# Graph network layers: edge messages, segment sums, normalized MLP, final LayerNorm

A Trainium2 kernel in raw Bass, and a series of changes to it. Each change is traced through the code, then its result is given.

Node rows plus `be` are kept in the DRAM `table`, and for each layer GPSIMD gathers 128 edge rows per tile, up to 32 tiles per block, in quads of up to four. VectorE forms each message as a maximum against `We_ps` times the negated edge weight, and TensorE sums messages per destination with one-hot matmuls into two 64-row windows of `pair_ps`, then shifts them into node blocks in `uT_ps`. ScalarE copies results out of PSUM, VectorE gathers batch statistics on `hT`, and a second matmul pass with `W2_sb` gives the next node features or, in the last layer, the rows for LayerNorm. A flag computed from `bad` selects this windowed branch or a slower one that accepts any destination order. Counting semaphores order all engines and DMAs, with thresholds computed from the layer and block index.

## The inputs

The reference program's inputs, by name, type and shape:

~~~text
x: float32 [1250, 512]
src: int32 [40000]
dst: int32 [40000]
edge_weight1: float32 [40000, 1]
L0_gnn_eps: float32 [4]
L0_gnn_We: float32 [4, 1, 512]
L0_gnn_be: float32 [4, 512]
L0_gnn_W1: float32 [4, 512, 512]
L0_gnn_b1: float32 [4, 512]
L0_gnn_gamma: float32 [4, 512]
L0_gnn_beta: float32 [4, 512]
L0_gnn_W2: float32 [4, 512, 512]
L0_gnn_b2: float32 [4, 512]
~~~

## The kernel

This version passes the check below.

~~~python
import concourse.bass as bass
from concourse import mybir
from contextlib import ExitStack
def gnn_layers(nc, x_pad, src_t, dst_t, w_t, We, be, W1, W2, b2, vectors, eps, out):
    fp32 = mybir.dt.float32
    bf16 = mybir.dt.bfloat16
    i32 = mybir.dt.int32
    ALU = mybir.AluOpType
    ACT = mybir.ActivationFunctionType
    P = 128
    L, D, _ = W1.shape
    C = D // P
    N = out.shape[0]
    BLOCKS = x_pad.shape[0] // P
    T_PAD = src_t.shape[1]
    EDGES = 32 * N
    WIN, RUN, MARGIN = 64, 8, 16
    PAIR = 2 * RUN
    STEP = 2 * PAIR
    T = -(-EDGES // P)
    LAST = T - (BLOCKS - 1) * STEP
    assert T_PAD == BLOCKS * STEP and STEP * P == P * EDGES // N
    QUADS = STEP // 4
    EPS = 1e-05
    TAIL = N - (BLOCKS - 1) * P + MARGIN
    GUARD = 2 * P
    PLACED = WIN + 2 * MARGIN
    table = nc.dram_tensor("node_table", (N, D), fp32, kind="Internal").ap()
    def quads_of(pairs, last_split=RUN):
        quads = []
        for pair, (tiles, split) in enumerate(zip(pairs, (RUN, last_split))):
            for n in range(0, len(tiles), 4):
                quads.append([(4 * len(quads) + k, pair * PAIR + j, int(j >= split))
                              for k, j in enumerate(tiles[n:n + 4])])
        return quads
    alternating = [k // 2 + RUN * (k % 2) for k in range(PAIR)]
    FULL = quads_of([alternating, alternating])
    SHORT = LAST - PAIR
    SPLIT = (SHORT + 1) // 2
    short = [k // 2 + SPLIT * (k % 2) for k in range(SHORT)]
    FINAL = quads_of([alternating, short], SPLIT)
    FQ = len(FINAL)
    def tiles_of(quads, h):
        tiles = [t for q in quads[4 * h:4 * h + 4] for t in q]
        windows = [[t for t in tiles if t[2] == win] for win in (0, 1)]
        return tiles, [w[0] for w in windows], [w[-1] for w in windows]
    ctx = ExitStack()
    with ctx:
        def sb(name, shape, dt=fp32):
            return ctx.enter_context(nc.sbuf_tensor(name, shape, dt))
        def sem(name):
            return ctx.enter_context(nc.semaphore(name))
        rows = sb("rows", [P, STEP, D])
        onehot = sb("onehot", [P, 2, PAIR, WIN])
        x_now = sb("x_now", [P, BLOCKS, D])
        x_in = sb("x_in", [P, BLOCKS, D])
        hT = sb("hT", [P, C, GUARD - MARGIN + BLOCKS * P])
        W1_sb = sb("W1_sb", [P, C, D])
        W2_sb = sb("W2_sb", [P, C, D])
        b2_bc = sb("b2_bc", [P, D])
        be_bc = sb("be_bc", [P, D])
        We_bc = sb("We_bc", [P, D])
        pair_sb = sb("pair_sb", [P, 2, D])
        carry = sb("carry", [P, D])
        u = sb("u", [P, D])
        uT = sb("uT", [P, C, P])
        src_all = sb("src_all", [P, T_PAD], i32)
        dst_all = sb("dst_all", [P, T_PAD], i32)
        w_all = sb("w_all", [P, T_PAD])
        rest = sb("rest", [P, T_PAD])
        w_parts = sb("w_parts", [P, T_PAD + STEP, 3], bf16)
        w_parts_cur = sb("w_parts_cur", [P, STEP, 3], bf16)
        onehot_bf = sb("onehot_bf", [P, 2, PAIR, WIN], bf16)
        negw_all = sb("negw_all", [P, T_PAD])
        row_all = sb("row_all", [P, T_PAD])
        local_all = sb("local_all", [P, T_PAD])
        starts = sb("starts", [P, T_PAD])
        outside = sb("outside", [P, T_PAD])
        src_cur = sb("src_cur", [P, STEP], i32)
        negw_cur = sb("negw_cur", [P, STEP])
        cols = sb("cols", [P, 2 * P])
        part = sb("part", [P, 1])
        upper = sb("upper", [P, 1])
        target = sb("target", [P, 1])
        ident = sb("ident", [P, P])
        place = sb("place", [P, 2 * P])
        ones = sb("ones", [P, P])
        node = sb("node", [P, BLOCKS])
        mask = sb("mask", [P, BLOCKS])
        mask_lo = sb("mask_lo", [P, BLOCKS])
        bad = sb("bad", [P, 1])
        ok = sb("ok", [P, 1])
        flag = sb("flag", [1, 1], i32)
        pair_w = sb("pair_w", [P, 2, BLOCKS + 1, 3])
        w_sum = sb("w_sum", [P, BLOCKS])
        w_sum_cur = sb("w_sum_cur", [P, 1])
        vec = sb("vec", [P, 3, C])
        eps_cur = sb("eps_cur", [P, 1])
        eps1 = sb("eps1", [P, 1])
        stats = sb("stats", [P, C, BLOCKS + 2, 6])
        mv = sb("mv", [P, C, 2])
        eps_col = sb("eps_col", [P, 1])
        std = sb("std", [P, C])
        rstd = sb("rstd", [P, C])
        bn_scale = sb("bn_scale", [P, C])
        bn_shift = sb("bn_shift", [P, C])
        bn_bias = sb("bn_bias", [P, C])
        ln_stats = sb("ln_stats", [P, BLOCKS, 6])
        ln_mv = sb("ln_mv", [P, BLOCKS, 2])
        ln_std = sb("ln_std", [P, BLOCKS])
        ln_rstd = sb("ln_rstd", [P, BLOCKS])
        src_one = sb("src_one", [P, 1], i32)
        negw_one = sb("negw_one", [P, 1])
        row_one = sb("row_one", [P, 1])
        onehot_block = sb("onehot_block", [P, P])
        def pb(name, shape):
            return ctx.enter_context(nc.psum_tensor(name, shape, fp32))
        We_ps = pb("We_ps", [P, D])
        pair_ps = [pb(f"pair_ps{h}", [P, D]) for h in range(2)]
        uT_ps = pb("uT_ps", [P, C, P])
        h_ps = pb("h_ps", [P, C, P])
        y_ps = [pb(f"y_ps{b}", [P, D]) for b in range(3)]
        x_loaded = [sem(f"x_loaded{k}") for k in range(BLOCKS // 2)]
        dst_loaded = sem("dst_loaded")
        w_loaded = sem("w_loaded")
        src_loaded = sem("src_loaded")
        be_loaded = sem("be_loaded")
        We_loaded = sem("We_loaded")
        iotas = sem("iotas")
        prep = sem("prep")
        masks_ready = sem("masks_ready")
        w_cols_ready = [sem(f"w_cols_ready{h}") for h in range(2)]
        w_onehot_ready = [sem(f"w_onehot_ready{h}") for h in range(2)]
        w_summed = [sem(f"w_summed{h}") for h in range(2)]
        w_cleared = sem("w_cleared")
        w_parts_ready = sem("w_parts_ready")
        w_copied = sem("w_copied")
        bad_counted = sem("bad_counted")
        bad_summed = sem("bad_summed")
        w_placed = sem("w_placed")
        w_sum_ready = sem("w_sum_ready")
        x_copied = sem("x_copied")
        flag_ready = sem("flag_ready")
        We_ready = sem("We_ready")
        staged = sem("staged")
        table_written = sem("table_written")
        params_free = sem("params_free")
        params_loaded = sem("params_loaded")
        cols_ready = sem("cols_ready")
        landed = [sem(f"landed{q}") for q in range(QUADS)]
        v_ready = [sem(f"v_ready{q}") for q in range(QUADS)]
        quad_summed = [sem(f"quad_summed{q}") for q in range(QUADS)]
        onehot_ready = sem("onehot_ready")
        pair_copied = [sem(f"pair_copied{h}") for h in range(2)]
        carry_cleared = sem("carry_cleared")
        carry_copied = sem("carry_copied")
        eps_ready = sem("eps_ready")
        u_scaled = sem("u_scaled")
        u_ready = sem("u_ready")
        block_summed = sem("block_summed")
        uT_copied = sem("uT_copied")
        h_summed = sem("h_summed")
        h_copied = sem("h_copied")
        h_part_summed = sem("h_part_summed")
        h_part_copied = sem("h_part_copied")
        stats_done = sem("stats_done")
        var_ready = sem("var_ready")
        std_ready = sem("std_ready")
        ln_var_ready = sem("ln_var_ready")
        ln_std_ready = sem("ln_std_ready")
        bn_chain = sem("bn_chain")
        bn_ready = sem("bn_ready")
        hr_ready = sem("hr_ready")
        y_summed = sem("y_summed")
        y_added = sem("y_added")
        x_updated = sem("x_updated")
        ln_chain = sem("ln_chain")
        ln_scaled = sem("ln_scaled")
        ln_ready = sem("ln_ready")
        out_written = sem("out_written")
        slow_cols = sem("slow_cols")
        slow_landed = sem("slow_landed")
        slow_chain = sem("slow_chain")
        slow_onehot = sem("slow_onehot")
        slow_summed = sem("slow_summed")
        slow_done = sem("slow_done")
        slow_cleared = sem("slow_cleared")
        slow_u = sem("slow_u")
        waited = sem("waited")
        def y_stage(b):
            return rows[:, b, :]
        def table_stage(b):
            return rows[:, STEP // 2 + b, :]
        def last_h(c):
            return h_ps[:, 0, :] if c == 0 else y_ps[c - 1][:, 0:P]
        SLOW_SUMS = 8
        def real_rows(b):
            lo = MARGIN if b == 0 else 0
            hi = TAIL if b == BLOCKS - 1 else P
            cuts = [lo, hi] if hi % 16 == 0 else [lo, hi - hi % 16, hi]
            return [(a, z, b * P - MARGIN + a) for a, z in zip(cuts, cuts[1:])]
        WRITES = 16 * sum(len(real_rows(b)) for b in range(BLOCKS))
        PARAMS = 16 * 7
        def quad_count(q, l, i):
            return (BLOCKS if q < FQ else BLOCKS - 1) * l + i
        def landed_count(q, l, i):
            if q < FQ - 1:
                return 64 * (BLOCKS * l + i)
            if q == FQ - 1:
                return (64 * (BLOCKS - 1) + 16 * len(FINAL[-1])) * l + 64 * i
            return 64 * (BLOCKS - 1) * l + 64 * i
        def wait_alone(engine, semaphore, value):
            engine.wait_ge(semaphore, value)
            engine.sem_inc(waited, 1)
        block = ctx.enter_context(nc.Block())
        @block.sync
        def _(sp):
            sp.dma_start(dst_all[:, :], dst_t).then_inc(dst_loaded, 16)
            sp.dma_start(be_bc[:, :], be[0:1, :].to_broadcast([P, D])).then_inc(be_loaded, 16)
            x_blocks = x_pad.rearrange("(b p) d -> p b d", p=P)
            for k, loaded in enumerate(x_loaded):
                sp.dma_start(x_in[:, 2 * k:2 * k + 2, :], x_blocks[:, 2 * k:2 * k + 2, :]).then_inc(loaded, 16)
            def write_table(l):
                for b in range(BLOCKS):
                    sp.wait_ge(staged, BLOCKS * l + b + 1)
                    for a, z, n in real_rows(b):
                        sp.dma_start(table[n:n + z - a, :], rows[a:z, STEP // 2 + b, :]).then_inc(table_written, 16)
            write_table(0)
            with sp.Fori(0, L) as l:
                wait_alone(sp, params_free, 3 * l + 3)
                sp.dma_start(eps_cur[:, :], eps[bass.ds(l, 1), :].to_broadcast([P, 1])).then_inc(params_loaded, 16)
                sp.dma_start(vec[:, :, :], vectors[bass.ds(l, 1), :, :, :].rearrange("o p v c -> p (o v) c")).then_inc(params_loaded, 16)
                sp.dma_start(W1_sb[:, :, :], W1[bass.ds(l, 1), :, :].rearrange("o (c p) d -> p (o c) d", p=P)).then_inc(params_loaded, 16)
                sp.dma_start(W2_sb[:, :, :], W2[bass.ds(l, 1), :, :].rearrange("o (c p) d -> p (o c) d", p=P)).then_inc(params_loaded, 16)
                sp.dma_start(b2_bc[:, :], b2[bass.ds(l, 1), :].to_broadcast([P, D])).then_inc(params_loaded, 16)
                sp.dma_start(be_bc[:, :], be[bass.ds(l + 1, 1), :].to_broadcast([P, D])).then_inc(params_loaded, 16)
                sp.dma_start(We_bc[:, :], We[bass.ds(l + 1, 1), :].to_broadcast([P, D])).then_inc(params_loaded, 16)
                with sp.If(l == L - 1):
                    for b in range(BLOCKS):
                        sp.wait_ge(ln_ready, b + 1)
                        for a, z, n in real_rows(b):
                            sp.dma_start(out[n:n + z - a, :], rows[a:z, b, :]).then_inc(out_written, 16)
                with sp.Else():
                    write_table(l + 1)
                sp.nop()
            sp.wait_ge(table_written, L * WRITES)
            sp.wait_ge(out_written, WRITES)
        @block.gpsimd
        def _(pool):
            nc.gpsimd.iota(cols[:, :], [[1, 2 * P]], base=0, channel_multiplier=0,
                           allow_small_or_imprecise_dtypes=True)
            nc.gpsimd.iota(part[:, :], [[0, 1]], base=0, channel_multiplier=1,
                           allow_small_or_imprecise_dtypes=True)
            nc.gpsimd.iota(node[:, :], [[P, BLOCKS]], base=-MARGIN, channel_multiplier=1,
                           allow_small_or_imprecise_dtypes=True)
            nc.gpsimd.iota(starts[:, :], [[WIN // 2, T_PAD // RUN], [0, RUN]], base=0, channel_multiplier=0,
                           allow_small_or_imprecise_dtypes=True).then_inc(iotas, 1)
            pool.wait_ge(iotas, 1)
            first = T - SHORT + SPLIT
            nc.gpsimd.iota(starts[:, first:T], [[0, T - first]], base=(T - SHORT) // RUN * (WIN // 2) + WIN // 2,
                           channel_multiplier=0, allow_small_or_imprecise_dtypes=True).then_inc(iotas, 1)
            def gather(quads, l, i):
                for q, quad in enumerate(quads):
                    if q % 4 == 0:
                        pool.wait_ge(cols_ready, 2 * BLOCKS * l + 2 * i + q // 4 + 1)
                    wait_alone(pool, quad_summed[q], quad_count(q, l, i) + 1)
                    for slot, tile, _ in quad:
                        nc.gpsimd.indirect_dma_start(
                            rows[:, slot, :], None, table[:, :],
                            bass.IndirectOffsetOnAxis(src_cur[:, tile:tile + 1], 0)).then_inc(landed[q], 16)
            pool.wait_ge(flag_ready, 1)
            slow = pool.value_load(flag[0:1, 0:1], min_val=0, max_val=1)
            with pool.Fori(0, L) as l:
                pool.wait_ge(table_written, WRITES * (l + 1))
                wait_alone(pool, x_updated, BLOCKS * l + 1)
                with pool.If(slow == 0):
                    with pool.Fori(0, BLOCKS - 1) as i:
                        gather(FULL, l, i)
                    gather(FINAL, l, BLOCKS - 1)
                with pool.Else():
                    with pool.Fori(0, T) as t:
                        wait_alone(pool, slow_cols, T * l + t + 1)
                        nc.gpsimd.indirect_dma_start(
                            rows[:, 0, :], None, table[:, :],
                            bass.IndirectOffsetOnAxis(src_one[:, 0:1], 0)).then_inc(slow_landed, 16)
                pool.nop()
        @block.scalar
        def _(act):
            act.dma_start(w_all[:, :], w_t).then_inc(w_loaded, 16)
            act.dma_start(src_all[:, :], src_t).then_inc(src_loaded, 16)
            act.dma_start(We_bc[:, :], We[0:1, :].to_broadcast([P, D])).then_inc(We_loaded, 16)
            def move_parts(step, h):
                nc.scalar.copy(w_parts_cur[:, h * PAIR:(h + 1) * PAIR, :],
                               w_parts[:, bass.ds(STEP * step + h * PAIR, PAIR), :]).then_inc(w_cols_ready[h], 1)
            act.wait_ge(w_parts_ready, 1)
            move_parts(0, 0)
            move_parts(0, 1)
            act.wait_ge(We_loaded, 16)
            nc.scalar.copy(We_ps[:, :], We_bc[:, :]).then_inc(We_ready, 1)
            def move_cols(step, h):
                nc.scalar.copy(src_cur[:, h * PAIR:(h + 1) * PAIR], src_all[:, bass.ds(STEP * step + h * PAIR, PAIR)])
                nc.scalar.copy(negw_cur[:, h * PAIR:(h + 1) * PAIR],
                               negw_all[:, bass.ds(STEP * step + h * PAIR, PAIR)]).then_inc(cols_ready, 1)
            act.wait_ge(src_loaded, 16)
            move_cols(0, 0)
            move_cols(0, 1)
            with act.Fori(0, BLOCKS) as i:
                for h in range(2):
                    act.wait_ge(w_summed[h], i + 2)
                    nc.scalar.mul(pair_w[:, h, bass.ds(i + 1, 1), :].rearrange("p o k -> p (o k)"),
                                  y_ps[h][:, 0:3], -1.0).then_inc(w_copied, 1)
                    move_parts(i + 1, h)
            for k, loaded in enumerate(x_loaded):
                act.wait_ge(loaded, 16)
                nc.scalar.copy(x_now[:, 2 * k:2 * k + 2, :], x_in[:, 2 * k:2 * k + 2, :]).then_inc(x_copied, 1)
            act.wait_ge(x_copied, len(x_loaded))
            act.wait_ge(w_sum_ready, 1)
            def scale_u(n, i):
                act.wait_ge(block_summed, n + 1)
                nc.scalar.copy(w_sum_cur[:, :], w_sum[:, bass.ds(i, 1)])
                nc.scalar.activation(u[:, :], x_now[:, bass.ds(i, 1), :].rearrange("p o d -> p (o d)"),
                                     ACT.Identity, scale=eps1[:, 0:1]).then_inc(u_scaled, 1)
            def copy_pair(h, n, summed, value):
                act.wait_ge(block_summed, n + 1)
                act.wait_ge(summed, value)
                nc.scalar.copy(pair_sb[:, h, :], pair_ps[h][:, :]).then_inc(pair_copied[h], 1)
            def finish_block(n, i):
                act.wait_ge(block_summed, n + 2)
                act.wait_ge(h_summed, n + 1)
                nc.scalar.copy(uT[:, :, :], uT_ps[:, :, :]).then_inc(uT_copied, 1)
            def finish_h(n, i):
                act.wait_ge(h_summed, n + 2)
                for c in range(C):
                    last = nc.scalar.activation(
                        hT[:, c:c + 1, bass.ds(P * i + GUARD - MARGIN, P)].rearrange("p o n -> p (o n)"),
                        h_ps[:, c, :], ACT.Identity, bias=vec[:, 0, c:c + 1])
                last.then_inc(h_copied, 1)
            act.wait_ge(flag_ready, 1)
            slow = act.value_load(flag[0:1, 0:1], min_val=0, max_val=1)
            with act.Fori(0, L) as l:
                act.wait_ge(params_loaded, PARAMS * (l + 1))
                nc.scalar.activation(eps1[:, :], eps_cur[:, :], ACT.Identity, bias=1.0).then_inc(eps_ready, 1)
                wait_alone(act, eps_ready, l + 1)
                with act.If(slow == 0):
                    with act.Fori(0, BLOCKS - 1) as i:
                        n = BLOCKS * l + i
                        scale_u(n, i)
                        act.wait_ge(v_ready[3], quad_count(3, l, i) + 1)
                        move_cols(i + 1, 0)
                        copy_pair(0, n, quad_summed[3], quad_count(3, l, i) + 2)
                        act.wait_ge(v_ready[7], quad_count(7, l, i) + 1)
                        move_cols(i + 1, 1)
                        copy_pair(1, n, quad_summed[7], quad_count(7, l, i) + 2)
                        finish_block(n, i)
                        nc.scalar.copy(carry[3 * P // 4:P, :], pair_sb[3 * P // 4:P, 1, :]).then_inc(carry_copied, 1)
                        finish_h(n, i)
                    i = BLOCKS - 1
                    n = BLOCKS * l + i
                    scale_u(n, i)
                    copy_pair(0, n, quad_summed[3], quad_count(3, l, i) + 2)
                    copy_pair(1, n, quad_summed[FQ - 1], quad_count(FQ - 1, l, i) + 2)
                    finish_block(n, i)
                    for c in range(C):
                        if c < C - 1:
                            act.wait_ge(h_part_summed, (C - 1) * l + c + 1)
                        else:
                            act.wait_ge(h_summed, n + 2)
                        nc.scalar.activation(hT[:, c, GUARD - MARGIN + P * i:GUARD - MARGIN + P * (i + 1)],
                                             last_h(c), ACT.Identity, bias=vec[:, 0, c:c + 1],
                                             ).then_inc(h_part_copied if c < C - 1 else h_copied, 1)
                with act.Else():
                    with act.Fori(0, T) as t:
                        act.wait_ge(slow_done, T * l + t + 1)
                        nc.scalar.copy(src_one[:, :], src_all[:, bass.ds(t, 1)])
                        nc.scalar.copy(row_one[:, :], row_all[:, bass.ds(t, 1)])
                        nc.scalar.copy(negw_one[:, :], negw_all[:, bass.ds(t, 1)]).then_inc(slow_cols, 1)
                    with act.Fori(0, BLOCKS) as i:
                        n = BLOCKS * l + i
                        scale_u(n, i)
                        finish_block(n, i)
                        finish_h(n, i)
                act.wait_ge(var_ready, l + 1)
                nc.scalar.activation(std[:, :], mv[:, :, 1], ACT.Sqrt, bias=eps_col[:, 0:1]).then_inc(std_ready, 1)
                act.wait_ge(bn_ready, l + 1)
                for b in range(BLOCKS):
                    at = GUARD - MARGIN + P * b
                    for c in range(C):
                        last = nc.scalar.activation(hT[:, c, at:at + P], hT[:, c, at:at + P], ACT.Relu,
                                                    bias=bn_bias[:, c:c + 1], scale=bn_scale[:, c:c + 1])
                    last.then_inc(hr_ready, 1)
                nc.scalar.copy(We_ps[:, :], We_bc[:, :]).then_inc(We_ready, 1)
                move_cols(0, 0)
                move_cols(0, 1)
                with act.If(l == L - 1):
                    for b in range(BLOCKS):
                        act.wait_ge(ln_var_ready, b + 1)
                        nc.scalar.activation(ln_std[:, b:b + 1], ln_mv[:, b, 1:2], ACT.Sqrt,
                                             bias=eps_col[:, 0:1]).then_inc(ln_std_ready, 1)
                with act.Else():
                    for b in range(BLOCKS):
                        act.wait_ge(y_added, BLOCKS * l + b + 1)
                        nc.scalar.activation(x_now[:, b, :], y_stage(b), ACT.Relu,
                                             scale=mask[:, b:b + 1]).then_inc(x_updated, 1)
                    wait_alone(act, x_updated, BLOCKS * (l + 1) + 1)
                act.sem_inc(params_free, 1)
        @block.vector
        def _(dve):
            done = [0]
            def then_wait(ins):
                done[0] += 1
                ins.then_inc(prep, 1)
                dve.wait_ge(prep, done[0])
            nc.vector.memset(ones[:, :], 1.0)
            nc.vector.memset(eps_col[:, :], EPS)
            nc.vector.memset(pair_w[:, :, 0:1, :], 0.0)
            nc.vector.memset(w_parts[:, T_PAD:, :], 0.0)
            for s in w_summed + quad_summed + pair_copied + [carry_copied, block_summed, uT_copied, h_summed,
                                                             h_copied, slow_done, x_updated]:
                dve.sem_inc(s, 1)
            dve.wait_ge(dst_loaded, 16)
            then_wait(nc.vector.tensor_scalar(row_all[:, :], dst_all[:, :], float(MARGIN), None, ALU.add))
            dve.wait_ge(iotas, 2)
            then_wait(nc.vector.tensor_tensor(local_all[:, :], row_all[:, :], starts[:, :], ALU.subtract))
            then_wait(nc.vector.tensor_scalar(outside[:, :], local_all[:, :], 0.0, None, ALU.is_lt))
            nc.vector.scalar_tensor_tensor(outside[:, :], local_all[:, :], float(WIN - 1), outside[:, :],
                                           ALU.is_gt, ALU.add, accum_out=bad[:, :]).then_inc(bad_counted, 1)
            dve.wait_ge(w_loaded, 16)
            then_wait(nc.vector.tensor_scalar(negw_all[:, :], w_all[:, :], -1.0, None, ALU.mult))
            left = negw_all
            for k in range(3):
                then_wait(nc.vector.tensor_copy(w_parts[:, 0:T_PAD, k], left[:, :]))
                if k < 2:
                    then_wait(nc.vector.tensor_tensor(rest[:, :], left[:, :], w_parts[:, 0:T_PAD, k], ALU.subtract))
                    left = rest
            dve.sem_inc(w_parts_ready, 1)
            dve.wait_ge(bad_summed, 1)
            then_wait(nc.vector.tensor_scalar(ok[:, :], y_ps[2][:, BLOCKS:BLOCKS + 1], 0.0, None, ALU.is_equal))
            nc.vector.tensor_scalar(flag[:, :], ok[0:1, 0:1], 0.0, None, ALU.is_equal).then_inc(flag_ready, 1)
            def make_onehot(i, h, to, ready):
                nc.vector.tensor_tensor(
                    to[:, h, :, :], cols[:, 0:WIN].unsqueeze(1).to_broadcast([P, PAIR, WIN]),
                    local_all[:, bass.ds(STEP * i + h * PAIR, PAIR)].unsqueeze(2).to_broadcast([P, PAIR, WIN]),
                    ALU.is_equal).then_inc(ready, 1)
            dve.wait_ge(be_loaded, 16)
            for k, loaded in enumerate(x_loaded):
                dve.wait_ge(loaded, 16)
                for b in (2 * k, 2 * k + 1):
                    nc.vector.tensor_tensor(table_stage(b), x_in[:, b, :], be_bc[:, :], ALU.add).then_inc(staged, 1)
            dve.wait_ge(staged, BLOCKS)
            dve.wait_ge(We_ready, 1)
            dve.sem_inc(params_free, 3)
            with dve.Fori(0, BLOCKS) as i:
                for h in range(2):
                    dve.wait_ge(w_summed[h], i + 1)
                    make_onehot(i, h, onehot_bf, w_onehot_ready[h])
            nc.vector.memset(hT[:, :, 0:GUARD], 0.0)
            nc.vector.memset(carry[:, :], 0.0)
            nc.vector.tensor_scalar(ident[:, :], cols[:, 0:P], part[:, 0:1], None, ALU.is_equal)
            nc.vector.tensor_scalar(mask_lo[:, :], node[:, :], 0.0, None, ALU.is_ge)
            then_wait(nc.vector.tensor_scalar(upper[:, :], part[:, :], float(WIN), -float(WIN - 2 * MARGIN),
                                              ALU.is_ge, ALU.mult))
            nc.vector.scalar_tensor_tensor(mask[:, :], node[:, :], float(N), mask_lo[:, :], ALU.is_lt, ALU.mult)
            then_wait(nc.vector.scalar_tensor_tensor(target[:, :], part[:, :], float(WIN), upper[:, :],
                                                     ALU.add, ALU.add))
            nc.vector.tensor_scalar(place[:, :], cols[:, :], target[:, 0:1], None,
                                    ALU.is_equal).then_inc(masks_ready, 1)
            dve.wait_ge(w_placed, 1)
            nc.vector.tensor_scalar(w_sum[:, :], y_ps[2][:, 0:BLOCKS], ok[:, 0:1], None,
                                    ALU.mult).then_inc(w_sum_ready, 1)
            def messages(quads, q, l, i):
                quad = quads[q]
                dve.wait_ge(landed[q], landed_count(q, l, i) + 16 * len(quad))
                for slot, tile, _ in quad:
                    last = nc.vector.scalar_tensor_tensor(rows[:, slot, :], We_ps[:, :], negw_cur[:, tile:tile + 1],
                                                          rows[:, slot, :], ALU.mult, ALU.max)
                last.then_inc(v_ready[q], 1)
            def finish_u(n, ready):
                dve.wait_ge(u_scaled, n + 1)
                return nc.vector.scalar_tensor_tensor(u[:, :], We_ps[:, :], w_sum_cur[:, 0:1], u[:, :],
                                                      ALU.mult, ALU.add).then_inc(ready, 1)
            def block_stats(n, i):
                dve.wait_ge(h_copied, n + 1)
                for c in range(C):
                    last = nc.vector.bn_stats(stats[:, c, bass.ds(i, 1), :].rearrange("p o s -> p (o s)"),
                                              hT[:, c:c + 1, bass.ds(P * i, P)].rearrange("p o n -> p (o n)"))
                return last
            def late_stats(slot, a, z):
                for c in range(C):
                    last = nc.vector.bn_stats(stats[:, c, slot, :], hT[:, c, a:z])
                return last
            def edge_step(quads, l, i):
                n = BLOCKS * l + i
                for h in range(2):
                    for q in ([3] if h == 0 else [FQ - 1, 7]):
                        dve.wait_ge(quad_summed[q], quad_count(q, l, i) + 1)
                    make_onehot(i, h, onehot, onehot_ready)
                    dve.wait_ge(cols_ready, 2 * BLOCKS * l + 2 * i + h + 1)
                    for q in range(4 * h, min(4 * h + 4, len(quads))):
                        messages(quads, q, l, i)
                        if q == 2:
                            finish_u(n, u_ready)
                        if q == 5:
                            block_stats(n, i)
                            if quads is FINAL:
                                late_stats(BLOCKS, GUARD + (BLOCKS - 2) * P, GUARD - MARGIN + (BLOCKS - 1) * P)
            dve.wait_ge(flag_ready, 1)
            slow = dve.value_load(flag[0:1, 0:1], min_val=0, max_val=1)
            with dve.Fori(0, L) as l:
                dve.wait_ge(x_updated, BLOCKS * l + 1)
                nc.vector.memset(carry[3 * P // 4:P, :], 0.0).then_inc(carry_cleared, 1)
                wait_alone(dve, We_ready, l + 1)
                with dve.If(slow == 0):
                    with dve.Fori(0, BLOCKS - 1) as i:
                        edge_step(FULL, l, i)
                    edge_step(FINAL, l, BLOCKS - 1)
                    for c in range(C):
                        if c < C - 1:
                            dve.wait_ge(h_part_copied, (C - 1) * l + c + 1)
                        else:
                            dve.wait_ge(h_copied, BLOCKS * l + BLOCKS + 1)
                        last = nc.vector.bn_stats(stats[:, c, BLOCKS + 1, :],
                                                  hT[:, c, GUARD - MARGIN + (BLOCKS - 1) * P:GUARD + N])
                    last.then_inc(stats_done, 1)
                with dve.Else():
                    sums = rows[:, SLOW_SUMS:SLOW_SUMS + BLOCKS, :]
                    dve.wait_ge(table_written, WRITES * (l + 1))
                    nc.vector.memset(sums, 0.0).then_inc(slow_cleared, 1)
                    wait_alone(dve, slow_cleared, l + 1)
                    with dve.Fori(0, T) as t:
                        k0 = (2 + BLOCKS) * (T * l + t)
                        dve.wait_ge(slow_landed, 16 * (T * l + t + 1))
                        nc.vector.scalar_tensor_tensor(rows[:, 0, :], We_ps[:, :], negw_one[:, 0:1], rows[:, 0, :],
                                                       ALU.mult, ALU.max).then_inc(slow_chain, 1)
                        dve.wait_ge(slow_chain, k0 + 1)
                        nc.vector.scalar_tensor_tensor(rows[:, 1, :], We_ps[:, :], negw_one[:, 0:1], rows[:, 0, :],
                                                       ALU.mult, ALU.subtract).then_inc(slow_chain, 1)
                        for b in range(BLOCKS):
                            m = BLOCKS * (T * l + t) + b
                            dve.wait_ge(slow_chain, k0 + 2 + b)
                            nc.vector.tensor_scalar(onehot_block[:, :], cols[:, 0:P], float(P * b), row_one[:, 0:1],
                                                    ALU.add, ALU.is_equal).then_inc(slow_onehot, 1)
                            dve.wait_ge(slow_summed, m + 1)
                            nc.vector.tensor_tensor(sums[:, b, :], sums[:, b, :], y_ps[0][:, :],
                                                    ALU.subtract).then_inc(slow_chain, 1)
                        dve.wait_ge(slow_chain, k0 + 2 + BLOCKS)
                        dve.sem_inc(slow_done, 1)
                    with dve.Fori(0, BLOCKS) as i:
                        n = BLOCKS * l + i
                        finish_u(n, slow_u)
                        dve.wait_ge(slow_u, n + 1)
                        nc.vector.tensor_tensor(
                            u[:, :], rows[:, bass.ds(SLOW_SUMS + i, 1), :].rearrange("p o d -> p (o d)"), u[:, :],
                            ALU.add).then_inc(u_ready, 1)
                        block_stats(n, i)
                    dve.wait_ge(h_copied, BLOCKS * l + BLOCKS + 1)
                    late_stats(BLOCKS, GUARD + (BLOCKS - 2) * P, GUARD - MARGIN + (BLOCKS - 1) * P)
                    late_stats(BLOCKS + 1, GUARD - MARGIN + (BLOCKS - 1) * P, GUARD + N).then_inc(stats_done, 1)
                wait_alone(dve, stats_done, l + 1)
                for c in range(C):
                    last = nc.vector.bn_aggr(mv[:, c, :], stats[:, c, 2:BLOCKS + 2, :].rearrange("p s k -> p (s k)"))
                last.then_inc(var_ready, 1)
                dve.wait_ge(std_ready, l + 1)
                nc.vector.reciprocal(rstd[:, :], std[:, :]).then_inc(bn_chain, 1)
                dve.wait_ge(bn_chain, 3 * l + 1)
                dve.wait_ge(params_loaded, PARAMS * (l + 1))
                nc.vector.tensor_tensor(bn_scale[:, :], rstd[:, :], vec[:, 1, :], ALU.mult).then_inc(bn_chain, 1)
                dve.wait_ge(bn_chain, 3 * l + 2)
                nc.vector.tensor_tensor(bn_shift[:, :], mv[:, :, 0], bn_scale[:, :], ALU.mult).then_inc(bn_chain, 1)
                dve.wait_ge(bn_chain, 3 * l + 3)
                nc.vector.tensor_tensor(bn_bias[:, :], vec[:, 2, :], bn_shift[:, :], ALU.subtract).then_inc(bn_ready, 1)
                def add_b2(b):
                    dve.wait_ge(y_summed, BLOCKS * l + b + 1)
                    nc.vector.tensor_tensor(y_stage(b), y_ps[b % 3][:, :], b2_bc[:, :], ALU.add).then_inc(y_added, 1)
                    dve.wait_ge(y_added, BLOCKS * l + b + 1)
                with dve.If(l == L - 1):
                    def ln_second(b):
                        dve.wait_ge(ln_std_ready, b + 1)
                        nc.vector.reciprocal(ln_rstd[:, b:b + 1], ln_std[:, b:b + 1]).then_inc(ln_scaled, 1)
                        dve.wait_ge(ln_scaled, b + 1)
                        nc.vector.tensor_scalar(y_stage(b), table_stage(b), ln_mv[:, b, 0:1], ln_rstd[:, b:b + 1],
                                                ALU.subtract, ALU.mult).then_inc(ln_ready, 1)
                    for b in range(BLOCKS):
                        add_b2(b)
                        nc.vector.scalar_tensor_tensor(table_stage(b), y_stage(b), 0.0, x_in[:, b, :],
                                                       ALU.max, ALU.add).then_inc(ln_chain, 1)
                        dve.wait_ge(ln_chain, 2 * b + 1)
                        nc.vector.bn_stats(ln_stats[:, b, :], table_stage(b)).then_inc(ln_chain, 1)
                        dve.wait_ge(ln_chain, 2 * b + 2)
                        nc.vector.bn_aggr(ln_mv[:, b, :], ln_stats[:, b, :]).then_inc(ln_var_ready, 1)
                        if b:
                            ln_second(b - 1)
                    ln_second(BLOCKS - 1)
                with dve.Else():
                    for b in range(BLOCKS):
                        add_b2(b)
                        nc.vector.scalar_tensor_tensor(table_stage(b), y_stage(b), 0.0, be_bc[:, :],
                                                       ALU.max, ALU.add).then_inc(staged, 1)
                    wait_alone(dve, staged, BLOCKS * (l + 2))
                dve.sem_inc(params_free, 1)
        @block.tensor
        def _(pe):
            pe.wait_ge(bad_counted, 1)
            nc.tensor.matmul(y_ps[2][:, BLOCKS:BLOCKS + 1], ones[:, :], bad[:, :],
                             start=True, stop=True).then_inc(bad_summed, 1)
            def sum_w(quads, h, i):
                pe.wait_ge(w_onehot_ready[h], i + 1)
                pe.wait_ge(w_cols_ready[h], i + 1)
                tiles, firsts, lasts = tiles_of(quads, h)
                for t in tiles:
                    _, tile, win = t
                    last = nc.tensor.matmul(y_ps[h][WIN * win:WIN * (win + 1), 0:3],
                                            onehot_bf[:, h, tile - h * PAIR, :], w_parts_cur[:, tile, :],
                                            start=t in firsts, stop=t in lasts)
                last.then_inc(w_summed[h], 1)
            with pe.Fori(0, BLOCKS - 1) as i:
                sum_w(FULL, 0, i)
                sum_w(FULL, 1, i)
            sum_w(FINAL, 0, BLOCKS - 1)
            sum_w(FINAL, 1, BLOCKS - 1)
            pe.wait_ge(masks_ready, 1)
            pe.wait_ge(flag_ready, 1)
            pe.wait_ge(w_copied, 2 * BLOCKS)
            sources = [(WIN, 0, 1), (0, 1, 1), (P, 1, 0)]
            for k in range(3):
                for m, (at, h, first) in enumerate(sources):
                    last = nc.tensor.matmul(y_ps[2][:, 0:BLOCKS], place[:, at:at + P],
                                            pair_w[:, h, first:first + BLOCKS, k],
                                            start=(k == 0 and m == 0), stop=(k == 2 and m == 2))
            last.then_inc(w_placed, 1)
            def sum_pair(quads, h, l, i):
                pe.wait_ge(pair_copied[h], BLOCKS * l + i + 1)
                pe.wait_ge(onehot_ready, 2 * BLOCKS * l + 2 * i + h + 1)
                _, firsts, lasts = tiles_of(quads, h)
                for q in range(4 * h, min(4 * h + 4, len(quads))):
                    pe.wait_ge(v_ready[q], quad_count(q, l, i) + 1)
                    for t in quads[q]:
                        slot, tile, win = t
                        last = nc.tensor.matmul(pair_ps[h][WIN * win:WIN * (win + 1), :],
                                                onehot[:, h, tile - h * PAIR, :], rows[:, slot, :],
                                                start=t in firsts, stop=t in lasts)
                    last.then_inc(quad_summed[q], 1)
                    if q == 5:
                        open_block(BLOCKS * l + i, l, i, True)
            def open_block(n, l, i, pairs):
                pe.wait_ge(u_ready, n + 1)
                pe.wait_ge(uT_copied, n + 1)
                chunks = [slice(c * P, (c + 1) * P) for c in range(C)]
                for c, f in enumerate(chunks):
                    last = nc.tensor.matmul(uT_ps[:, c, :], u[:, f], ident[:, :], start=(c == 0),
                                            stop=not pairs, skip_group_check=True)
                if not pairs:
                    last.then_inc(block_summed, 1)
                    return
                pe.wait_ge(carry_cleared, l + 1)
                pe.wait_ge(carry_copied, (BLOCKS - 1) * l + i + 1)
                for c, f in enumerate(chunks):
                    nc.tensor.matmul(uT_ps[:, c, 0:PLACED - WIN], carry[:, f], place[:, P:WIN + PLACED],
                                     start=False, stop=False, skip_group_check=True)
                pe.wait_ge(pair_copied[0], n + 2)
                for c, f in enumerate(chunks):
                    nc.tensor.matmul(uT_ps[:, c, 0:PLACED], pair_sb[:, 0, f], place[:, WIN:WIN + PLACED],
                                     start=False, stop=False, skip_group_check=True)
            def close_block(n):
                pe.wait_ge(pair_copied[1], n + 2)
                for c in range(C):
                    last = nc.tensor.matmul(uT_ps[:, c, WIN:P], pair_sb[:, 1, c * P:(c + 1) * P],
                                            place[:, WIN:P], start=False, stop=True, skip_group_check=True)
                last.then_inc(block_summed, 1)
            def product_h(n, l, apart=False):
                pe.wait_ge(params_loaded, PARAMS * (l + 1))
                pe.wait_ge(uT_copied, n + 2)
                pe.wait_ge(h_copied, n + 1)
                for c in range(C):
                    for k in range(C):
                        last = nc.tensor.matmul(last_h(c) if apart else h_ps[:, c, :],
                                                W1_sb[:, k, c * P:(c + 1) * P], uT[:, k, :],
                                                start=(k == 0), stop=(k == C - 1))
                    if c == C - 1:
                        last.then_inc(h_summed, 1)
                    elif apart:
                        last.then_inc(h_part_summed, 1)
            pe.wait_ge(flag_ready, 1)
            slow = pe.value_load(flag[0:1, 0:1], min_val=0, max_val=1)
            with pe.Fori(0, L) as l:
                with pe.If(slow == 0):
                    with pe.Fori(0, BLOCKS - 1) as i:
                        sum_pair(FULL, 0, l, i)
                        sum_pair(FULL, 1, l, i)
                        close_block(BLOCKS * l + i)
                        product_h(BLOCKS * l + i, l)
                    i = BLOCKS - 1
                    sum_pair(FINAL, 0, l, i)
                    sum_pair(FINAL, 1, l, i)
                    close_block(BLOCKS * l + i)
                    product_h(BLOCKS * l + i, l, apart=True)
                with pe.Else():
                    with pe.Fori(0, T) as t:
                        for b in range(BLOCKS):
                            pe.wait_ge(slow_onehot, BLOCKS * (T * l + t) + b + 1)
                            nc.tensor.matmul(y_ps[0][:, :], onehot_block[:, :], rows[:, 1, :],
                                             start=True, stop=True).then_inc(slow_summed, 1)
                    with pe.Fori(0, BLOCKS) as i:
                        open_block(BLOCKS * l + i, l, i, False)
                        product_h(BLOCKS * l + i, l)
                for b in range(BLOCKS):
                    pe.wait_ge(hr_ready, BLOCKS * l + b + 1)
                    if b >= 3:
                        pe.wait_ge(y_added, BLOCKS * l + b - 2)
                    at = GUARD - MARGIN + P * b
                    for c in range(C):
                        last = nc.tensor.matmul(y_ps[b % 3][:, :], hT[:, c, at:at + P], W2_sb[:, c, :],
                                                start=(c == 0), stop=(c == C - 1))
                    last.then_inc(y_summed, 1)
                pe.wait_ge(y_summed, BLOCKS * (l + 1))
                pe.sem_inc(params_free, 1)
def kernel(**inputs):
    import numpy as np
    import concourse.bacc as bacc
    from concourse.bass_utils import run_bass_kernel_spmd
    P, STEP, MARGIN = 128, 32, 16
    x = np.asarray(inputs["x"])
    N, D = x.shape
    src, dst, w = (np.asarray(inputs[k]).reshape(-1) for k in ("src", "dst", "edge_weight1"))
    blocks = -(-(N + MARGIN) // P)
    edges = blocks * STEP * P
    def padded(a, size, fill, before=0):
        out = np.full((size,) + a.shape[1:], fill, a.dtype)
        out[before:before + a.shape[0]] = a
        return out
    def by_tile(a, fill):
        return np.ascontiguousarray(padded(a, edges, fill).reshape(-1, P).T)
    We, be, W1, b1, gamma, beta, W2, b2, eps = (
        np.asarray(inputs["L0_gnn_" + k]) for k in ("We", "be", "W1", "b1", "gamma", "beta", "W2", "b2", "eps"))
    L = W1.shape[0]
    vectors = np.stack([v.reshape(L, D // P, P).transpose(0, 2, 1) for v in (b1, gamma, beta)], axis=2)
    arrays = {
        "x_pad": padded(x, blocks * P, 0, before=MARGIN),
        "src_t": by_tile(src, 0),
        "dst_t": by_tile(dst, N),
        "w_t": by_tile(w, 0),
        "We": padded(We.reshape(L, D), L + 1, 0),
        "be": padded(be, L + 1, 0),
        "W1": W1, "W2": W2, "b2": b2,
        "vectors": np.ascontiguousarray(vectors),
        "eps": eps.reshape(L, 1),
    }
    nc = bacc.Bacc("TRN2", target_bir_lowering=False, num_devices=1)
    args = [nc.dram_tensor(name, a.shape, mybir.dt.from_np(a.dtype), kind="ExternalInput").ap()
            for name, a in arrays.items()]
    out = nc.dram_tensor("out", (N, D), mybir.dt.float32, kind="ExternalOutput").ap()
    gnn_layers(nc, *args, out)
    result = run_bass_kernel_spmd(nc, [arrays], core_ids=[0])
    return result.results[0]["out"]
~~~

## The check

Each version is built for the chip and then run in the instruction-level simulator with its race detector on. The run must end, and the outputs must be finite and agree with the reference within bounds. A version can fail by a data race (a PSUM bank conflict among them), a semaphore race, a deadlock, NaN or inf, wrong values, a read of memory that it has not written, or a refusal by the build. The simulator fills memory that was never written with NaN and refuses most reads of bytes that still belong to an earlier tile.

## Change 1, to the kernel above

~~~diff
--- before.py
+++ after.py
@@ -127,6 +127,7 @@
         be_loaded = sem("be_loaded")
         We_loaded = sem("We_loaded")
         iotas = sem("iotas")
+        cleared = sem("cleared")
         prep = sem("prep")
         masks_ready = sem("masks_ready")
         w_cols_ready = [sem(f"w_cols_ready{h}") for h in range(2)]
@@ -259,6 +260,8 @@
             first = T - SHORT + SPLIT
             nc.gpsimd.iota(starts[:, first:T], [[0, T - first]], base=(T - SHORT) // RUN * (WIN // 2) + WIN // 2,
                            channel_multiplier=0, allow_small_or_imprecise_dtypes=True).then_inc(iotas, 1)
+            nc.gpsimd.memset(hT[:, :, 0:GUARD], 0.0)
+            nc.gpsimd.memset(carry[:, :], 0.0).then_inc(cleared, 1)
             def gather(quads, l, i):
                 for q, quad in enumerate(quads):
                     if q % 4 == 0:
@@ -314,6 +317,8 @@
                 act.wait_ge(loaded, 16)
                 nc.scalar.copy(x_now[:, 2 * k:2 * k + 2, :], x_in[:, 2 * k:2 * k + 2, :]).then_inc(x_copied, 1)
             act.wait_ge(x_copied, len(x_loaded))
+            act.wait_ge(w_placed, 1)
+            nc.scalar.activation(w_sum[:, :], y_ps[2][:, 0:BLOCKS], ACT.Copy, scale=ok[:, 0:1]).then_inc(w_sum_ready, 1)
             act.wait_ge(w_sum_ready, 1)
             def scale_u(n, i):
                 act.wait_ge(block_summed, n + 1)
@@ -385,9 +390,8 @@
                 for b in range(BLOCKS):
                     at = GUARD - MARGIN + P * b
                     for c in range(C):
-                        last = nc.scalar.activation(hT[:, c, at:at + P], hT[:, c, at:at + P], ACT.Relu,
-                                                    bias=bn_bias[:, c:c + 1], scale=bn_scale[:, c:c + 1])
-                    last.then_inc(hr_ready, 1)
+                        nc.scalar.activation(hT[:, c, at:at + P], hT[:, c, at:at + P], ACT.Relu,
+                                             bias=bn_bias[:, c:c + 1], scale=bn_scale[:, c:c + 1]).then_inc(hr_ready, 1)
                 nc.scalar.copy(We_ps[:, :], We_bc[:, :]).then_inc(We_ready, 1)
                 move_cols(0, 0)
                 move_cols(0, 1)
@@ -422,7 +426,7 @@
             dve.wait_ge(iotas, 2)
             then_wait(nc.vector.tensor_tensor(local_all[:, :], row_all[:, :], starts[:, :], ALU.subtract))
             then_wait(nc.vector.tensor_scalar(outside[:, :], local_all[:, :], 0.0, None, ALU.is_lt))
-            nc.vector.scalar_tensor_tensor(outside[:, :], local_all[:, :], float(WIN - 1), outside[:, :],
+            nc.vector.scalar_tensor_tensor(outside[:, :], local_all[:, :], float(3), outside[:, :],
                                            ALU.is_gt, ALU.add, accum_out=bad[:, :]).then_inc(bad_counted, 1)
             dve.wait_ge(w_loaded, 16)
             then_wait(nc.vector.tensor_scalar(negw_all[:, :], w_all[:, :], -1.0, None, ALU.mult))
@@ -446,15 +450,6 @@
                 dve.wait_ge(loaded, 16)
                 for b in (2 * k, 2 * k + 1):
                     nc.vector.tensor_tensor(table_stage(b), x_in[:, b, :], be_bc[:, :], ALU.add).then_inc(staged, 1)
-            dve.wait_ge(staged, BLOCKS)
-            dve.wait_ge(We_ready, 1)
-            dve.sem_inc(params_free, 3)
-            with dve.Fori(0, BLOCKS) as i:
-                for h in range(2):
-                    dve.wait_ge(w_summed[h], i + 1)
-                    make_onehot(i, h, onehot_bf, w_onehot_ready[h])
-            nc.vector.memset(hT[:, :, 0:GUARD], 0.0)
-            nc.vector.memset(carry[:, :], 0.0)
             nc.vector.tensor_scalar(ident[:, :], cols[:, 0:P], part[:, 0:1], None, ALU.is_equal)
             nc.vector.tensor_scalar(mask_lo[:, :], node[:, :], 0.0, None, ALU.is_ge)
             then_wait(nc.vector.tensor_scalar(upper[:, :], part[:, :], float(WIN), -float(WIN - 2 * MARGIN),
@@ -464,9 +459,13 @@
                                                      ALU.add, ALU.add))
             nc.vector.tensor_scalar(place[:, :], cols[:, :], target[:, 0:1], None,
                                     ALU.is_equal).then_inc(masks_ready, 1)
-            dve.wait_ge(w_placed, 1)
-            nc.vector.tensor_scalar(w_sum[:, :], y_ps[2][:, 0:BLOCKS], ok[:, 0:1], None,
-                                    ALU.mult).then_inc(w_sum_ready, 1)
+            dve.wait_ge(staged, BLOCKS)
+            dve.wait_ge(We_ready, 1)
+            dve.sem_inc(params_free, 3)
+            with dve.Fori(0, BLOCKS) as i:
+                for h in range(2):
+                    dve.wait_ge(w_summed[h], i + 1)
+                    make_onehot(i, h, onehot_bf, w_onehot_ready[h])
             def messages(quads, q, l, i):
                 quad = quads[q]
                 dve.wait_ge(landed[q], landed_count(q, l, i) + 16 * len(quad))
@@ -507,6 +506,7 @@
             slow = dve.value_load(flag[0:1, 0:1], min_val=0, max_val=1)
             with dve.Fori(0, L) as l:
                 dve.wait_ge(x_updated, BLOCKS * l + 1)
+                dve.wait_ge(cleared, 1)
                 nc.vector.memset(carry[3 * P // 4:P, :], 0.0).then_inc(carry_cleared, 1)
                 wait_alone(dve, We_ready, l + 1)
                 with dve.If(slow == 0):
@@ -639,7 +639,7 @@
                                                 onehot[:, h, tile - h * PAIR, :], rows[:, slot, :],
                                                 start=t in firsts, stop=t in lasts)
                     last.then_inc(quad_summed[q], 1)
-                    if q == 5:
+                    if q == 4:
                         open_block(BLOCKS * l + i, l, i, True)
             def open_block(n, l, i, pairs):
                 pe.wait_ge(u_ready, n + 1)
@@ -703,11 +703,14 @@
                         open_block(BLOCKS * l + i, l, i, False)
                         product_h(BLOCKS * l + i, l)
                 for b in range(BLOCKS):
-                    pe.wait_ge(hr_ready, BLOCKS * l + b + 1)
+                    if b > 0:
+                        pe.wait_ge(hr_ready, C * (BLOCKS * l + b + 1))
                     if b >= 3:
                         pe.wait_ge(y_added, BLOCKS * l + b - 2)
                     at = GUARD - MARGIN + P * b
                     for c in range(C):
+                        if b == 0:
+                            pe.wait_ge(hr_ready, C * BLOCKS * l + c + 1)
                         last = nc.tensor.matmul(y_ps[b % 3][:, :], hT[:, c, at:at + P], W2_sb[:, c, :],
                                                 start=(c == 0), stop=(c == C - 1))
                     last.then_inc(y_summed, 1)
~~~

The change moves the `hT` and `carry` memsets to GPSIMD and `w_sum` to ScalarE, signals `hr_ready` per chunk, reorders VectorE setup, opens blocks after quad 4, and lowers the `bad` threshold to 3. Two things are to be checked: whether `cleared` orders both memsets before every later access of those bytes, and whether the branch that `flag` selects produces correct sums with the `w_sum` it receives.

GPSIMD clears `hT[:, :, 0:GUARD]`, then `carry`, whose memset raises `cleared`. By the Trainium skill's GPSIMD page, a Q7 core starts an instruction after its share of the previous one, and completion needs all eight cores, so `cleared` at 1 covers both memsets. VectorE waits for it before `carry_cleared`, `u_ready` and every `bn_stats`. In either branch `open_block` waits for `u_ready`, so ScalarE's later writes of `hT` and `carry` follow through `block_summed` and `h_summed`.

`bad` now counts local rows below 0 or above 3. If it is nonzero, `ok` is 0, ScalarE writes `w_sum` as 0, and the slow branch adds each edge's weight term itself. If it is zero, all rows lie inside the 64-row window and the fast branch is valid with `w_sum` kept. `w_placed` follows `flag_ready`, hence `ok`.

`hr_ready` rises by C per block, matching `C * (BLOCKS * l + b + 1)` and the chunk waits. After quad 4, `open_block` needs `u_ready`, raised after quad 2, and `pair_copied[0]`, which needs quad 3.

Verdict: it passes the check.

Result: the version passed the check.

## Change 2, to the kernel above

~~~diff
--- before.py
+++ after.py
@@ -637,7 +637,7 @@
                         slot, tile, win = t
                         last = nc.tensor.matmul(pair_ps[h][WIN * win:WIN * (win + 1), :],
                                                 onehot[:, h, tile - h * PAIR, :], rows[:, slot, :],
-                                                start=t in firsts, stop=t in lasts)
+                                                start=(t == firsts[win]), stop=(t == lasts[win]))
                     last.then_inc(quad_summed[q], 1)
                     if q == 5:
                         open_block(BLOCKS * l + i, l, i, True)
~~~

In `sum_pair`, the change sets the matmul's `start` and `stop` by comparing `t` with `firsts[win]` and `lasts[win]` in place of testing list membership. Two things are to be checked: whether index `win` of the lists from `tiles_of` holds the tiles of that same window, and whether each window of `pair_ps[h]` receives exactly one `start`, on its first matmul, in every half.

`tiles_of` builds `windows` with `for win in (0, 1)`, filtering on `t[2] == win`, and takes `w[0]` and `w[-1]` in that order. Index 0 therefore holds window 0 and index 1 window 1. The loop unpacks `slot, tile, win = t`, so `win` is the same `t[2]`, and `firsts[win]` belongs to the window that the matmul writes.

In half 0 of `FULL` the slots run 0 to 15 with windows alternating, so `firsts` is `[(0, 0, 0), (1, 8, 1)]` and `lasts` is `[(14, 7, 0), (15, 15, 1)]`. Slots are unique, so each tuple equals one entry only, and each window gets one `start` on its first matmul and one `stop` on its last. Half 1 begins with slots 16 and 17 in windows 0 and 1. The short list of `FINAL` also alternates, because even `k` stays below `SPLIT` and odd `k` reaches it.

The windows occupy partitions 0-63 and 64-127. The Trainium skill's PSUM page makes groups in different 32-partition quadrants independent, so the `start` of window 1 leaves the partial sum of window 0 intact.

Verdict: it passes the check.

Result: the version passed the check.

## Change 3, to the kernel above

~~~diff
--- before.py
+++ after.py
@@ -314,6 +314,8 @@
                 act.wait_ge(loaded, 16)
                 nc.scalar.copy(x_now[:, 2 * k:2 * k + 2, :], x_in[:, 2 * k:2 * k + 2, :]).then_inc(x_copied, 1)
             act.wait_ge(x_copied, len(x_loaded))
+            act.wait_ge(w_placed, 1)
+            nc.scalar.activation(w_sum[:, :], y_ps[2][:, 0:BLOCKS], ACT.Copy, scale=ok[:, 0:1]).then_inc(w_sum_ready, 1)
             act.wait_ge(w_sum_ready, 1)
             def scale_u(n, i):
                 act.wait_ge(block_summed, n + 1)
~~~

The change adds, on ScalarE, a wait for `w_placed` and an activation that writes `w_sum` from `y_ps[2]` scaled by `ok` and increments `w_sum_ready`. Two things are to be checked: whether all writes of `w_sum`, on ScalarE and VectorE, are ordered against one another, and whether `w_sum_ready` at 1 guarantees that every such write has completed before `scale_u` reads `w_sum`.

VectorE keeps its `dve.wait_ge(w_placed, 1)` and its `tensor_scalar` into `w_sum`. ScalarE now runs its own activation into `w_sum` behind its own `act.wait_ge(w_placed, 1)`. Both engines are released by the same TensorE increment, and neither waits for the other, so the two writes of `w_sum` are unordered.

`w_sum_ready` now receives two increments, one from each engine. `act.wait_ge(w_sum_ready, 1)` passes on either one, so ScalarE can reach `scale_u` on the strength of its own write while VectorE is still writing. Value 1 does not cover every write.

Each instruction reads its source before it writes, so an earlier fault is met on the input side. Both read `y_ps[2][:, 0:BLOCKS]` over all 128 partitions: the same PSUM bank and the same four quadrants, with no wait ordering one against the other. The Trainium skill's PSUM page states that two engines on one bank and quadrant at once collide, read against read included, and that the reads return wrong data. On a chip `w_sum` itself can be corrupted.

Verdict: it fails with a data race.

Result: the version failed with a data race.

~~~text
PsumBankConflict: PSUM bank conflict (core 0): Activation READ(y_ps2) and the earlier DVE READ(y_ps2) both use PSUM bank 7, partitions 0-31, and nothing orders them: the earlier instruction is DVE instruction #55 and engine Activation is only synchronized with DVE instructions through #54. Two engines may not access one 2048-byte PSUM bank within the same 32-partition quadrant at the same time, reads included and whether or not their bytes overlap (here partitions 0-127 on DVE and 0-127 on Activation): the bank is one single-ported RAM per partition and the hardware does not arbitrate. On trn2 the NEFF runs to completion and NRT reports TRAINIUM_NC_ERROR_TYPE_PSUM_COLLISION (NRT_EXEC_COMPLETED_WITH_ERR, code 1004), a colliding read can return corrupted data and a colliding Activation or DVE write is mostly dropped; measured for every pairing of a PE write, an Activation read or write and a DVE read or write in one block, clean across quadrants and across banks. Order the two with a semaphore wait, or put them on different banks. (neuron-cc's scheduler fences such pairs, in a pass concourse does not run; Tile serializes the accesses to each PSUM bank.)
[cut]
~~~
